# A change to a kernel

A Trainium2 kernel in raw Bass. Each change is traced through the code before it is run; then its result is given, and at the end why.

## The inputs

From the reference program:

~~~python
kernel_name = 'mk_gnn_resnorm_d1_gnn_r8_ba2033'
_drawn_inputs = setup_inputs
def setup_inputs(seed: int=0):
    np.random.seed(seed)
    _w = jnp.asarray
    def _rec_inputs():
        import jax
        import jax.numpy as jnp
        _gk = jax.random.key(seed)
        x = -0.000202 + 1 * jax.random.normal(jax.random.fold_in(_gk, 1), (6250, 128), jnp.float32)
        _s = jax.random.randint(jax.random.fold_in(_gk, 2), (100000,), 0, 6250, jnp.int32)
        _d = jax.random.randint(jax.random.fold_in(_gk, 3), (100000,), 0, 6250, jnp.int32)
        _loop = jnp.arange(6250, dtype=jnp.int32)
        src = jnp.concatenate([_s, _d, _loop])
        dst = jnp.concatenate([_d, _s, _loop])
        _o = jnp.argsort(dst, stable=True)
        src = src[_o]
        dst = dst[_o]
        edge_type_8 = jax.random.randint(jax.random.fold_in(_gk, 12), (206250,), 0, 8, jnp.int32)
        return (x, src, dst, edge_type_8)
    x, src, dst, edge_type_8 = _rec_inputs()
    def _L0_gnn_setup():
        import jax, jax.numpy as jnp
        import numpy as np
        N_NODES = 6250
        N_EDGES = 80000
        D_FEAT = 128
        NUM_RELS = 8
        EPS = 0.0
        key = jax.random.key(seed)
        k_feat, k_w, k_et, k_src, k_dst = jax.random.split(key, 5)
        feat = jax.random.normal(k_feat, (N_NODES, D_FEAT), dtype=jnp.float32)
        W = jax.random.normal(k_w, (NUM_RELS, D_FEAT, D_FEAT), dtype=jnp.float32) * 0.05
        etypes = jax.random.randint(k_et, (N_EDGES,), 0, NUM_RELS, dtype=jnp.int32)
        src = jax.random.randint(k_src, (N_EDGES,), 0, N_NODES, dtype=jnp.int32)
        dst = jax.random.randint(k_dst, (N_EDGES,), 0, N_NODES, dtype=jnp.int32)
        return {'feat': feat, 'W': W, 'etypes': etypes, 'src': src, 'dst': dst}
    _L0_gnn_all = _L0_gnn_setup()
    _L0_gnn_in = {k: v for k, v in _L0_gnn_all.items() if k in ('W',)}
    del _L0_gnn_all
    return {'x': x, 'src': src, 'dst': dst, 'edge_type_8': edge_type_8, 'L0_gnn_W': _L0_gnn_in['W']}
def setup_inputs(seed=0):
    import zlib
    import numpy as np
    out = dict(_drawn_inputs(seed))
    spreads = {}
    factors = {}
    for name, (base, spread) in spreads.items():
        noise = np.random.default_rng([zlib.crc32(name.encode()), seed]).standard_normal(out[name].shape)
        drawn = base * np.exp(spread * noise) if base else spread * noise
        out[name] = jnp.asarray(drawn.astype(out[name].dtype))
    for name, factor in factors.items():
        out[name] = (out[name] * factor).astype(out[name].dtype)
    return out
~~~

## The kernel

This version passes the check below. Parts that the changes do not touch are left out, as marked.

~~~python
import concourse.bass as bass
from concourse import mybir
from contextlib import ExitStack
FP32 = mybir.dt.float32
BF16 = mybir.dt.bfloat16
I32 = mybir.dt.int32
I16 = mybir.dt.int16
ALU = mybir.AluOpType
ACT = mybir.ActivationFunctionType
AX = mybir.AxisListType
EPS = 1e-5
P = 128
CH = 4
GE = CH * P
WIN = 24
SLOTS = 8
TURN = 16
QUART = 4
PARTS = 3
BANK = 512
PAD_DST = 32767
def build(nc, x, src, dst, etype, W, out):
    N, D = x.shape
    E = src.shape[0]
    R = W.shape[0]
    KEYS = WIN * R
    GROUPS = -(-E // GE)
    BLOCKS = -(-GROUPS // P)
    FULL = E // GE - (BLOCKS - 1) * P
    TAIL = E - (E // GE) * GE
    TURNS = GROUPS // (TURN + 1)
    DENSE = TURNS
    GATHERED = GROUPS - DENSE
    REST = GATHERED - TURNS * TURN
    ROUNDS = GATHERED // SLOTS
    assert REST == 3 * QUART and GATHERED - ROUNDS * SLOTS == QUART and TAIL > 0
    NODE_WINS = -(-N // BANK)
    ACC = NODE_WINS * BANK
    TILES = -(-N // P)
    LAST = N - (TILES - 1) * P
    PER = BANK // D
    BATCHES = -(-TILES // PER)
    SPLITS = 7
    ST = TILES // SPLITS
    assert ACC >= N + WIN and ST * SPLITS == TILES
    KEY_END = R * N
    assert (PAD_DST - N) * R > KEY_END and PAD_DST >= ACC
    CUTS = [0, 13, 25, 37, TILES]
    PIECES = len(CUTS) - 1
    WIDE = max(b - a for a, b in zip(CUTS, CUTS[1:]))
    SLOT_PIECES = [[n] for n in range(14)] + [[14, 15], []]
    ctx = ExitStack()
    with ctx:
        def sb(name, shape, dt=FP32):
            return ctx.enter_context(nc.sbuf_tensor(name, shape, dt))
        def ps(name):
            return ctx.enter_context(nc.psum_tensor(name, [P, BANK], FP32))
        def sem(name):
            return ctx.enter_context(nc.semaphore(name))
        acc = sb("acc", [D, ACC])
# ... lines 61 to 66 left out
        COLS = BLOCKS * P * CH
# ... lines 68 to 75 left out
        key_t = sb("key_t", [P, COLS])
        typ_t = sb("typ_t", [P, COLS], I16)
        dst_t = sb("dst_t", [P, COLS], I16)
        bases = sb("bases", [1, GROUPS], I32)
        W_sb = sb("W_sb", [D, R, D])
        x_parts = sb("x_parts", [P, TILES, PARTS, D], BF16)
        iota = sb("iota", [P, R * P])
# ... lines 83 to 87 left out
        ones = sb("ones", [P, 1])
        src_slot = sb("src_slot", [P, SLOTS + 1, CH], I32)
        rows = sb("rows", [P, SLOTS, CH, D])
        rows_d = sb("rows_d", [P, CH, D])
        src_b = sb("src_b", [P, 2, P], I32)
        node1h = sb("node1h", [P, 2, WIDE, P], BF16)
        onehot = sb("onehot", [P, QUART + 1, CH, KEYS])
        z_sb = sb("z_sb", [D, 2, R, QUART + 1, WIN])
        far_key = sb("far_key", [P, GE])
        lowest = sb("lowest", [P, BLOCKS])
        highest = sb("highest", [P, BLOCKS])
        low_high = sb("low_high", [P, 2])
        far = sb("far", [P, 1])
        flag = sb("flag", [1, 1], I32)
# ... lines 102 to 108 left out
        p_const = ps("p_const")
        key_iota = p_const[:, 0:KEYS]
        tile_nodes = p_const[:, BANK // 2:BANK // 2 + TILES]
        p_flag = p_const[0:1, BANK - 1:BANK]
        p_turn = [ps("p_turn0"), ps("p_turn1")]
        p_z = [ps("p_z0"), ps("p_z1")]
        p_zd = ps("p_zd")[:, 0:KEYS]
        p_h = [ps("p_h0"), ps("p_h1")]
        p_y = [p_turn[0], p_turn[1], p_z[0], p_z[1]]
        src_in = [sem(f"src_in{b}") for b in range(BLOCKS)]
        dst_typ_in = [sem(f"dst_typ_in{b}") for b in range(BLOCKS)]
        bases_in = sem("bases_in")
# ... lines 121 to 126 left out
        const_in_psum = sem("const_in_psum")
# ... lines 128 to 133 left out
        turned_out = sem("turned_out")
        far_parts = sem("far_parts")
        far_counted = sem("far_counted")
        far_summed = sem("far_summed")
        flag_ready = sem("flag_ready")
# ... lines 139 to 149 left out
        z_ready = sem("z_ready")
        z_copied = sem("z_copied")
        h_ready = sem("h_ready")
        added = sem("added")
# ... lines 154 to 175 left out
        stored = [sem(f"stored{i}") for i in range(4)]
        def is0(k):
            return isinstance(k, int) and k == 0
        def pos(k, s):
            return s if is0(k) else k * (TURN + 1) + (s - 1 + (s >= QUART))
        def pos_d(k):
            return k * (TURN + 1) + (QUART - 1)
        def through(k, q):
            return k * (TURN + 1) + QUART * (q + 1)
        def two_back(k, q):
            return (k, q - 2) if q >= 2 else (k - 1, q + 2)
        def n_stores(i, upto):
            n = 0
            for b in range(i, upto, 4):
                t0, t1 = b * PER, min(TILES, (b + 1) * PER)
                whole = min(t1, N // P)
                n += (whole > t0) + (whole < t1)
            return n
        block = ctx.enter_context(nc.Block())
        @block.sync
        def _(sp):
            def load(dram, into, b, done):
                n = P if b < BLOCKS - 1 else FULL
                e0 = b * P * GE
                sp.dma_start(into[0:n, b, :], dram[e0:e0 + n * GE].rearrange("(g e) -> g e", e=GE)).then_inc(done, 16)
                if b == BLOCKS - 1:
                    sp.dma_start(into[n:n + 1, b, 0:TAIL],
                                 dram[e0 + n * GE:E].rearrange("(g e) -> g e", g=1)).then_inc(done, 16)
            load(src, src_raw, 0, src_in[0])
            load(dst, dst_raw, 0, dst_typ_in[0])
            load(etype, typ_raw, 0, dst_typ_in[0])
            sp.wait_ge(pads_set, 3)
            for b in range(1, BLOCKS):
                load(src, src_raw, b, src_in[b])
                load(dst, dst_raw, b, dst_typ_in[b])
                load(etype, typ_raw, b, dst_typ_in[b])
            sp.dma_start(bases[0:1, 0:GROUPS - 1],
                         dst[0:(GROUPS - 1) * GE].rearrange("(o g e) -> o g e", o=1, e=GE)[:, :, 0],
                         allow_slow_non_contiguous=True).then_inc(bases_in, 16)
            sp.dma_start(bases[0:1, GROUPS - 1:GROUPS],
                         dst[(GROUPS - 1) * GE:(GROUPS - 1) * GE + 1].rearrange("(o g) -> o g", o=1)).then_inc(bases_in, 16)
            sp.dma_start(W_sb[:, :, :], W.rearrange("r i o -> i r o")).then_inc(w_in, 16)
            sp.wait_ge(x_pad, 1)
            sp.dma_start(x_f[:, 0:TILES - 1, :],
                         x[0:(TILES - 1) * P, :].rearrange("(t p) d -> p t d", p=P)).then_inc(x_in, 16)
            sp.dma_start(x_f[0:LAST, TILES - 1, :], x[(TILES - 1) * P:N, :]).then_inc(x_in, 16)
            def spread_src(k):
                for j in range(CH):
                    if not (isinstance(k, int) and j < 2):
                        sp.wait_ge(node1h_ready, (k - 1) * (CH * PIECES) + (j - 1) * PIECES)
                    sp.dma_start(src_b[:, j % 2, :],
                                 src[bass.ds(k * GE + j * P, P)].rearrange("(o e) -> o e", o=1).to_broadcast([P, P])
                                 ).then_inc(src_b_in[j % 2], 16)
# ... lines 229 to 243 left out
        def _(pool):
# ... lines 245 to 252 left out
            def gather(into, slot, done):
                for j in range(CH):
                    pool.indirect_dma_start(into[:, j, :], None, x[:, :],
                                            bass.IndirectOffsetOnAxis(ap=src_slot[:, slot, j:j + 1], axis=0)).then_inc(done, 16)
            pool.wait_ge(turned_out, 1)
            for s in range(SLOTS):
                pool.wait_ge(idx_ready[s], 1)
                gather(rows[:, s, :, :], s, landed[s])
            gather(rows_d, SLOTS, landed_d)
            with pool.Fori(2, ROUNDS + 1) as k:
                for s in range(SLOTS):
                    pool.wait_ge(turned_out, 1)
                    pool.wait_ge(idx_ready[s], k)
                    gather(rows[:, s, :, :], s, landed[s])
            for s in range(QUART):
                pool.wait_ge(idx_ready[s], ROUNDS + 1)
                gather(rows[:, s, :, :], s, landed[s])
            pool.wait_ge(flag_ready, 1)
            with pool.If(pool.value_load(flag[0:1, 0:1]) > 0):
                with pool.Fori(1, GROUPS + 1) as g1:
                    pool.wait_ge(turned_out, 1)
                    pool.wait_ge(st_idx, g1)
                    gather(rows[:, 0, :, :], 0, st_landed)
        @block.scalar
        def _(act):
            for b in range(BLOCKS):
                act.wait_ge(src_in[b], 16 if b < BLOCKS - 1 else 32)
                nc.scalar.copy(src_f[:, b, :], src_raw[:, b, :]).then_inc(src_cast, 1)
                for q, table in enumerate((src_t, key_t, typ_t, dst_t)):
                    n = 4 * b + q
                    act.wait_ge(turned, n + 1)
                    nc.scalar.copy(table[:, b * GE:(b + 1) * GE].rearrange("p (g j) -> p g j", j=CH),
                                   p_turn[n % 2][:, :].rearrange("p (j g) -> p g j", j=CH)).then_inc(turned_out, 1)
                    if n == 0:
                        act.wait_ge(turned_out, 1)
                        nc.scalar.copy(src_slot[:, SLOTS, :], src_t[:, 0:CH])
                        for s in range(SLOTS):
                            nc.scalar.copy(src_slot[:, s, :], src_t[:, (DENSE + s) * CH:(DENSE + s + 1) * CH]
                                           ).then_inc(idx_ready[s], 1)
                        act.wait_ge(iota_ready, 4)
                        nc.scalar.copy(key_iota, iota[:, 0:KEYS]).then_inc(const_in_psum, 1)
                        nc.scalar.copy(tile_nodes, nodes_of[:, :]).then_inc(const_in_psum, 1)
            def quarter(k, q, refill=True, n=QUART):
                for i in range(n):
                    s = q * QUART + i
                    act.wait_ge(z_ready, pos(k, s) + 1)
                    if i == 0 and not (is0(k) and q < 2):
                        act.wait_ge(h_ready, 4 * k + (q - 1))
                    nc.scalar.copy(z_sb[:, q % 2, :, i, :],
                                   p_z[s % 2][:, 0:KEYS].rearrange("p (d r) -> p r d", r=R)).then_inc(z_copied, 1)
                    if refill:
                        g = k * TURN + (DENSE + s + SLOTS)
                        nc.scalar.copy(src_slot[:, s % SLOTS, :], src_t[:, bass.ds(g * CH, CH)]
                                       ).then_inc(idx_ready[s % SLOTS], 1)
                    if is0(k):
                        split(s)
                if q == 0 and not is0(k):
                    act.wait_ge(z_ready, pos_d(k) + 1)
                    nc.scalar.copy(z_sb[:, 0, :, QUART, :],
                                   p_zd.rearrange("p (d r) -> p r d", r=R)).then_inc(z_copied, 1)
            def split(s):
                i = s - 4
                if 0 <= i < SPLITS:
                    act.wait_ge(x_in, 32)
                    nc.scalar.copy(x_parts[:, i * ST:(i + 1) * ST, 0, :], x_f[:, i * ST:(i + 1) * ST, :]).then_inc(x_hi, 1)
                i = s - 5
                if 0 <= i < SPLITS:
                    act.wait_ge(x_less_hi, i + 1)
                    nc.scalar.copy(x_parts[:, i * ST:(i + 1) * ST, 1, :], x_f[:, i * ST:(i + 1) * ST, :]).then_inc(x_mid, 1)
            for q in range(4):
                quarter(0, q)
            with act.Fori(1, TURNS) as k:
                for q in range(4):
                    quarter(k, q)
            quarter(TURNS, 0)
            quarter(TURNS, 1, refill=False)
            quarter(TURNS, 2, refill=False)
            act.wait_ge(far_summed, 1)
            nc.scalar.copy(flag[0:1, 0:1], p_flag).then_inc(flag_ready, 1)
            act.wait_ge(flag_ready, 1)
            with act.If(act.value_load(flag[0:1, 0:1]) > 0):
                def stray_group(g):
                    if not isinstance(g, int):
                        act.wait_ge(st_z_ready, g * CH)
                    nc.scalar.copy(src_slot[:, 0, :], src_t[:, bass.ds(g * CH, CH)]).then_inc(st_idx, 1)
                    for j in range(CH):
                        act.wait_ge(st_z_ready, g * CH + (j + 1))
                        for h in range(2):
                            last = nc.scalar.copy(st_z[:, 4 * h:4 * h + 4, :],
                                                  p_turn[h][:, :].rearrange("p (r e) -> p r e", e=P))
                        last.then_inc(st_z_copied, 1)
                        act.wait_ge(st_m_ready, g * CH + (j + 1))
                        nc.scalar.copy(st_msg[:, j, :], p_z[0][:, 0:D]).then_inc(st_m_copied, 1)
# ... lines 346 to 348 left out
            def deviations(b):
                t0, t1 = b * PER, min(TILES, (b + 1) * PER)
                n = min(P, N - t0 * P)
                act.wait_ge(aggregated, t1)
                nc.scalar.activation(std[0:n, t0:t1], mean_var[0:n, t0:t1, 1], ACT.Sqrt,
                                     bias=eps[0:n, 0:1], scale=1.0).then_inc(std_known, 1)
# ... lines 355 to 369 left out
        def _(dve):
# ... lines 371 to 388 left out
            def look_for_strays():
                for b in range(BLOCKS):
                    if b >= 1:
                        dve.wait_ge(far_parts, 3 * b)
                    nc.vector.scalar_tensor_tensor(far_key[:, :], key_f[:, b, :], float(KEY_END), key_f[:, b, :],
                                                   ALU.is_lt, ALU.mult).then_inc(far_parts, 1)
                    nc.vector.tensor_reduce(lowest[:, b:b + 1], key_f[:, b, :], AX.X, ALU.min).then_inc(far_parts, 1)
                    dve.wait_ge(far_parts, 3 * b + 2)
                    nc.vector.tensor_reduce(highest[:, b:b + 1], far_key[:, :], AX.X, ALU.max).then_inc(far_parts, 1)
                dve.wait_ge(far_parts, 3 * BLOCKS)
                nc.vector.tensor_reduce(low_high[:, 0:1], lowest[:, :], AX.X, ALU.min).then_inc(far_parts, 1)
                nc.vector.tensor_reduce(low_high[:, 1:2], highest[:, :], AX.X, ALU.max).then_inc(far_parts, 1)
                dve.wait_ge(far_parts, 3 * BLOCKS + 2)
                nc.vector.tensor_scalar(far[:, :], low_high[:, 0:1], 0.0, None, ALU.is_lt).then_inc(far_parts, 1)
                dve.wait_ge(far_parts, 3 * BLOCKS + 3)
                nc.vector.scalar_tensor_tensor(far[:, :], low_high[:, 1:2], float(KEYS), far[:, :],
                                               ALU.is_ge, ALU.add).then_inc(far_counted, 1)
            def build_onehot(g, i):
                kt = key_t[:, bass.ds(g * CH, CH)]
                nc.vector.tensor_tensor(onehot[:, i, :, :], key_iota.unsqueeze(1).to_broadcast([P, CH, KEYS]),
                                        kt.unsqueeze(2).to_broadcast([P, CH, KEYS]), ALU.is_equal).then_inc(onehot_ready, 1)
            def add_window(g, at, quarter_n, half, i, first=False):
                base = dve.value_load(bases[0:1, bass.ds(g, 1)], min_val=0, max_val=N - 1)
                if not first:
                    dve.wait_ge(added, at)
                dve.wait_ge(h_ready, quarter_n + 1)
                window = acc[:, bass.ds(base, WIN)]
                nc.vector.tensor_tensor(window, window, p_h[half][:, i * WIN:(i + 1) * WIN], ALU.add).then_inc(added, 1)
            def add_quarter(k, q):
                for i in range(QUART):
                    s = q * QUART + i
                    add_window(k * TURN + (DENSE + s), pos(k, s), 4 * k + q, q % 2, i, is0(k) and s == 0)
                if q == 0 and not is0(k):
                    add_window(k - 1, pos_d(k), 4 * k, 0, QUART)
            def compare_nodes(k, n):
                j, c = n // PIECES, n % PIECES
                t0, t1 = CUTS[c], CUTS[c + 1]
                if c == 0:
                    dve.wait_ge(src_b_in[j % 2], ((k - 1) * 2 + (j // 2 + 1)) * 16)
                dve.wait_ge(node1h_used, k * (CH * PIECES) + (n - 1))
                nc.vector.tensor_tensor(node1h[:, n % 2, 0:t1 - t0, :],
                                        src_b[:, j % 2, :].unsqueeze(1).to_broadcast([P, t1 - t0, P]),
                                        tile_nodes[:, t0:t1].unsqueeze(2).to_broadcast([P, t1 - t0, P]),
                                        ALU.is_equal).then_inc(node1h_ready, 1)
            def build_rows(k, j):
                dve.wait_ge(node1h_used, k * (CH * PIECES) + (j + 1) * PIECES)
                dve.wait_ge(z_ready, pos_d(k) + 1)
                nc.vector.tensor_reduce(rows_d[:, j, :], p_turn[j % 2][:, 0:PARTS * D].rearrange("p (a d) -> p d a", a=PARTS),
                                        AX.X, ALU.add).then_inc(rows_built, 1)
            def quarter(k, q, dense=True, n=QUART):
                for i in range(n):
                    s = q * QUART + i
                    if not (is0(k) and q == 0):
                        before = pos(k, s - QUART) if q else pos(k - 1, s + TURN - QUART)
                        dve.wait_ge(z_ready, before + 1)
                    build_onehot(k * TURN + (DENSE + s), i)
                    if is0(k):
                        split(s)
                    elif dense:
                        for piece in SLOT_PIECES[s]:
                            compare_nodes(k, piece)
                        if q >= 1 and i == 1:
                            build_rows(k, q - 1)
                if q == 0 and not is0(k):
                    dve.wait_ge(z_ready, pos_d(k - 1) + 1)
                    build_onehot(k - 1, QUART)
                if not (is0(k) and q < 2):
                    add_quarter(*two_back(k, q))
            def split(s):
                i = s - 8
                if 0 <= i < SPLITS:
                    dve.wait_ge(x_hi, i + 1)
                    piece = x_f[:, i * ST:(i + 1) * ST, :]
                    nc.vector.tensor_tensor(piece, piece, x_parts[:, i * ST:(i + 1) * ST, 0, :], ALU.subtract).then_inc(x_less_hi, 1)
                i = s - 9
                if 0 <= i < SPLITS:
                    dve.wait_ge(x_mid, i + 1)
                    nc.vector.tensor_tensor(x_parts[:, i * ST:(i + 1) * ST, 2, :], x_f[:, i * ST:(i + 1) * ST, :],
                                            x_parts[:, i * ST:(i + 1) * ST, 1, :], ALU.subtract).then_inc(x_split, 1)
            dve.wait_ge(turned_out, 2)
            dve.wait_ge(const_in_psum, 2)
            quarter(0, 0)
            look_for_strays()
            dve.wait_ge(turned_out, 4 * BLOCKS)
            dve.wait_ge(far_counted, 1)
            nc.vector.memset(x_f[:, TILES - 1, :], 0.0).then_inc(x_pad, 1)
            nc.vector.memset(acc[:, :], 0.0).then_inc(acc_zero, 1)
            dve.wait_ge(acc_zero, 3)
            dve.wait_ge(bases_in, 32)
            for q in range(1, 4):
                quarter(0, q)
            dve.wait_ge(added, through(0, 1))
            for b in range(BATCHES):
                n = min(PER, TILES - b * PER) * P
                if b < BATCHES - 1:
# ... lines 484 to 491 left out
                    last_add.then_inc(rows_built, CH)
            dve.wait_ge(res_added, BATCHES - 1)
            dve.wait_ge(rows_built, CH)
            with dve.Fori(1, TURNS) as k:
                for q in range(4):
                    quarter(k, q)
                build_rows(k, CH - 1)
            for q in range(3):
                quarter(TURNS, q, dense=False)
            add_quarter(TURNS, 1)
            add_quarter(TURNS, 2)
            dve.wait_ge(added, GROUPS)
            dve.wait_ge(flag_ready, 1)
            with dve.If(dve.value_load(flag[0:1, 0:1]) > 0):
                nc.vector.tensor_scalar(outside, key_t[:, :], 0.0, None, ALU.is_lt).then_inc(st_keyed, 1)
                nc.vector.tensor_scalar(stray, typ_t[:, :], float(P), pid1[:, 0:1], ALU.mult, ALU.add).then_inc(st_keyed, 1)
                dve.wait_ge(st_keyed, 2)
                nc.vector.scalar_tensor_tensor(outside, key_t[:, :], float(KEYS), outside,
                                               ALU.is_ge, ALU.add).then_inc(st_keyed, 1)
                dve.wait_ge(st_keyed, 3)
                nc.vector.tensor_tensor(stray, stray, outside, ALU.mult).then_inc(st_keyed, 1)
                dve.wait_ge(st_keyed, 4)
                nc.vector.tensor_scalar(stray, stray, -1.0, None, ALU.add).then_inc(st_keyed, 1)
                dve.wait_ge(st_keyed, 5)
                def stray_group(g):
                    first = isinstance(g, int)
                    for j in range(CH):
                        if not (first and j == 0):
                            dve.wait_ge(st_z_ready, g * CH + j)
                        nc.vector.tensor_tensor(st_key1h, iota[:, :],
                                                stray[:, bass.ds(g * CH + j, 1)].to_broadcast([P, R * P]),
                                                ALU.is_equal).then_inc(st_onehot, 1)
                    if not first:
                        dve.wait_ge(st_added, g * NODE_WINS)
                        dve.wait_ge(st_dstep, g * NODE_WINS)
                    nc.vector.tensor_copy(st_dst[:, :], dst_t[:, bass.ds(g * CH, CH)]).then_inc(st_keyed, 1)
                    with dve.Fori(0, NODE_WINS) as w:
                        n = g * NODE_WINS + w
                        dve.wait_ge(st_keyed, g + 6)
                        nc.vector.tensor_tensor(st_dst1h,
                                                iota[:, 0:BANK].unsqueeze(1).to_broadcast([P, CH, BANK]),
                                                st_dst[:, :].unsqueeze(2).to_broadcast([P, CH, BANK]),
                                                ALU.is_equal).then_inc(st_win, 1)
                        dve.wait_ge(st_win, n + 1)
                        nc.vector.tensor_scalar(st_dst[:, :], st_dst[:, :], float(-BANK), None,
                                                ALU.add).then_inc(st_dstep, 1)
                        dve.wait_ge(st_dstep, n + 1)
                        dve.wait_ge(st_sum, n + 1)
                        nodes = acc[:, bass.ds(w * BANK, BANK)]
                        nc.vector.tensor_tensor(nodes, nodes, p_z[1][:, :], ALU.add).then_inc(st_added, 1)
# ... lines 542 to 555 left out
            def finish(b):
                t0, t1 = b * PER, min(TILES, (b + 1) * PER)
                n = min(P, N - t0 * P)
                dve.wait_ge(std_known, b + 1)
                nc.vector.reciprocal(rstd[0:n, t0:t1], std[0:n, t0:t1]).then_inc(rstd_known, 1)
                dve.wait_ge(rstd_known, b + 1)
                nc.vector.scalar_tensor_tensor(shift[0:n, t0:t1], mean_var[0:n, t0:t1, 0], -1.0, rstd[0:n, t0:t1],
                                               ALU.mult, ALU.mult).then_inc(norm_known, 1)
# ... lines 564 to 569 left out
        def _(pe):
            pe.wait_ge(ident_ready, 2)
            for b in range(BLOCKS):
                for q, listed in enumerate((src_f, key_f, typ_f, dst_f)):
# ... lines 574 to 580 left out
                    for j in range(CH):
                        last = nc.tensor.transpose(p_turn[n % 2][:, j * P:(j + 1) * P], listed[:, b, j * P:(j + 1) * P],
                                                   ident[:, :])
                    last.then_inc(turned, 1)
            def sums(k, s):
                at = pos(k, s)
                pe.wait_ge(landed[s % SLOTS], (k * 2 + (s // SLOTS + 1)) * (16 * CH))
                pe.wait_ge(onehot_ready, at + 1)
                if not (is0(k) and s < 2):
                    pe.wait_ge(z_copied, (pos(k, s - 2) if s >= 2 else pos(k - 1, s + TURN - 2)) + 1)
                for j in range(CH):
                    last = nc.tensor.matmul(p_z[s % 2][:, 0:KEYS], rows[:, s % SLOTS, j, :], onehot[:, s % QUART, j, :],
                                            start=(j == 0), stop=(j == CH - 1))
                last.then_inc(z_ready, 1)
            def sums_dense(k):
                pe.wait_ge(landed_d, 16 * CH)
                pe.wait_ge(rows_built, k * CH)
                pe.wait_ge(onehot_ready, pos_d(k) + 1)
                pe.wait_ge(z_copied, pos_d(k - 1) + 1)
                for j in range(CH):
                    last = nc.tensor.matmul(p_zd, rows_d[:, j, :], onehot[:, QUART, j, :],
                                            start=(j == 0), stop=(j == CH - 1))
                last.then_inc(z_ready, 1)
            def products(k, q):
                n = QUART + (q == 0 and not is0(k))
                pe.wait_ge(z_copied, through(k, q))
                if not (is0(k) and q < 2):
                    pe.wait_ge(added, through(*two_back(k, q)))
                for r in range(R):
                    last = nc.tensor.matmul(p_h[q % 2][:, 0:n * WIN], W_sb[:, r, :],
                                            z_sb[:, q % 2, r, 0:n, :].rearrange("p i d -> p (i d)"),
                                            start=(r == 0), stop=(r == R - 1))
                last.then_inc(h_ready, 1)
            def dense_piece(k, n):
                j, c = n // PIECES, n % PIECES
                at = (k - 1) * (CH * PIECES) + n
                pe.wait_ge(node1h_ready, at + 1)
                if c == 0:
                    if j < 2:
                        pe.wait_ge(res_added, BATCHES - 1)
                    pe.wait_ge(rows_built, k * CH + (j - 1))
                for t in range(CUTS[c], CUTS[c + 1]):
                    last = nc.tensor.matmul(p_turn[j % 2][:, 0:PARTS * D], node1h[:, n % 2, t - CUTS[c], :],
                                            x_parts[:, t, :, :].rearrange("p a d -> p (a d)"),
                                            start=(t == 0), stop=(t == TILES - 1))
                last.then_inc(node1h_used, 1)
            def turn(k, quarters=4, dense=True):
                for q in range(quarters):
                    for s in range(q * QUART, (q + 1) * QUART):
                        sums(k, s)
                        if s == QUART - 1 and not is0(k):
                            sums_dense(k)
                        if dense and not is0(k):
                            for piece in SLOT_PIECES[s]:
                                dense_piece(k, piece)
                    if q >= 1:
                        products(k, q - 1)
                    elif not is0(k):
                        products(k - 1, 3)
            pe.wait_ge(w_in, 16)
            turn(0)
            pe.wait_ge(x_split, SPLITS)
            for b in range(BATCHES):
                if b >= 2:
                    pe.wait_ge(res_added, b - 1)
                for i in range(min(PER, TILES - b * PER)):
# ... lines 647 to 649 left out
                if b < BATCHES - 1:
                    last.then_inc(res_ready, 1)
                else:
                    last.then_inc(node1h_used, CH * PIECES)
            with pe.Fori(1, TURNS) as k:
                turn(k)
            turn(TURNS, quarters=3, dense=False)
            products(TURNS, 2)
            pe.wait_ge(far_counted, 1)
            pe.wait_ge(const_in_psum, 2)
            nc.tensor.matmul(p_flag, far[:, :], ones[:, :], start=True, stop=True).then_inc(far_summed, 1)
            pe.wait_ge(flag_ready, 1)
            with pe.If(pe.value_load(flag[0:1, 0:1]) > 0):
                def stray_group(g):
                    pe.wait_ge(st_landed, (g + 1) * (16 * CH))
                    for j in range(CH):
                        pe.wait_ge(st_onehot, g * CH + (j + 1))
                        for h in range(2):
                            last = nc.tensor.matmul(p_turn[h][:, :], rows[:, 0, j, :], st_key1h[:, h * BANK:(h + 1) * BANK],
                                                    start=True, stop=True)
                        last.then_inc(st_z_ready, 1)
                        pe.wait_ge(st_z_copied, g * CH + (j + 1))
                        if j >= 1:
                            pe.wait_ge(st_m_copied, g * CH + j)
                        for r in range(R):
                            last = nc.tensor.matmul(p_z[0][:, 0:D], st_z[:, r, :], W_sb[:, r, :],
                                                    start=(r == 0), stop=(r == R - 1))
                        last.then_inc(st_m_ready, 1)
                    with pe.Fori(0, NODE_WINS) as w:
                        pe.wait_ge(st_m_copied, (g + 1) * CH)
                        pe.wait_ge(st_win, g * NODE_WINS + w + 1)
                        for j in range(CH):
                            last = nc.tensor.matmul(p_z[1][:, :], st_msg[:, j, :], st_dst1h[:, j, :],
                                                    start=(j == 0), stop=(j == CH - 1))
                        last.then_inc(st_sum, 1)
# ... lines 685 to 697 left out
def kernel(x, src, dst, edge_type_8, L0_gnn_W):
# ... lines 699 to 703 left out
    for name, a in (("x", x), ("src", src), ("dst", dst), ("edge_type", edge_type_8), ("W", L0_gnn_W)):
        a = np.ascontiguousarray(a)
        arrays[f"in_{name}"] = a
        args.append(nc.dram_tensor(f"in_{name}", a.shape, mybir.dt.from_np(a.dtype), kind="ExternalInput").ap())
    args.append(nc.dram_tensor("out_0", arrays["in_x"].shape, FP32, kind="ExternalOutput").ap())
# ... lines 709 to 711 left out
~~~

## The check

Each version is built for the chip and then run in the instruction-level simulator with its race detector on. The run must end, and the outputs must be finite and agree with the reference within bounds. A version can fail by a data race, a semaphore race, a deadlock, NaN or inf, wrong values, a read of memory that it has not written, or a refusal by the build. The simulator fills memory that was never written with NaN and refuses most reads of bytes that still belong to an earlier tile.

## Change 1, to the kernel above

~~~diff
--- before.py
+++ after.py
@@ -13,9 +13,11 @@
 CH = 4
 GE = CH * P
 WIN = 24
-SLOTS = 8
-TURN = 16
-QUART = 4
+SLOTS = 7
+TURN = 14
+LOT = 7
+LOTS = TURN // LOT
+DAT = 3
 PARTS = 3
 BANK = 512
 PAD_DST = 32767
@@ -33,7 +35,11 @@
     GATHERED = GROUPS - DENSE
     REST = GATHERED - TURNS * TURN
     ROUNDS = GATHERED // SLOTS
-    assert REST == 3 * QUART and GATHERED - ROUNDS * SLOTS == QUART and TAIL > 0
+    REST_SLOTS = GATHERED - ROUNDS * SLOTS
+    REST_LOTS = [min(LOT, REST - n) for n in range(0, REST, LOT)]
+    BASE0 = -DENSE % 4
+    assert TURNS * TURN + SLOTS <= GATHERED
+    assert len(REST_LOTS) >= 2 and REST_SLOTS > 0 and TAIL > 0 and LOTS % 2 == 0
     NODE_WINS = -(-N // BANK)
     ACC = NODE_WINS * BANK
     TILES = -(-N // P)
@@ -48,7 +54,8 @@
     CUTS = [0, 13, 25, 37, TILES]
     PIECES = len(CUTS) - 1
     WIDE = max(b - a for a, b in zip(CUTS, CUTS[1:]))
-    SLOT_PIECES = [[n] for n in range(14)] + [[14, 15], []]
+    SLOT_PIECES = [[0], [1], [2], [3], [4, 5], [6], [7], [8], [9], [10, 11], [12], [13], [14, 15], []]
+    ROWS_AT = [4, 7, 10, TURN]
     ctx = ExitStack()
     with ctx:
         def sb(name, shape, dt=FP32):
@@ -76,7 +83,7 @@
         key_t = sb("key_t", [P, COLS])
         typ_t = sb("typ_t", [P, COLS], I16)
         dst_t = sb("dst_t", [P, COLS], I16)
-        bases = sb("bases", [1, GROUPS], I32)
+        bases = sb("bases", [1, BASE0 + GROUPS], I32)
         W_sb = sb("W_sb", [D, R, D])
         x_parts = sb("x_parts", [P, TILES, PARTS, D], BF16)
         iota = sb("iota", [P, R * P])
@@ -91,8 +98,8 @@
         rows_d = sb("rows_d", [P, CH, D])
         src_b = sb("src_b", [P, 2, P], I32)
         node1h = sb("node1h", [P, 2, WIDE, P], BF16)
-        onehot = sb("onehot", [P, QUART + 1, CH, KEYS])
-        z_sb = sb("z_sb", [D, 2, R, QUART + 1, WIN])
+        onehot = sb("onehot", [P, LOT + 1, CH, KEYS])
+        z_sb = sb("z_sb", [D, 2, R, LOT + 1, WIN])
         far_key = sb("far_key", [P, GE])
         lowest = sb("lowest", [P, BLOCKS])
         highest = sb("highest", [P, BLOCKS])
@@ -109,11 +116,11 @@
         p_const = ps("p_const")
         key_iota = p_const[:, 0:KEYS]
         tile_nodes = p_const[:, BANK // 2:BANK // 2 + TILES]
-        p_flag = p_const[0:1, BANK - 1:BANK]
         p_turn = [ps("p_turn0"), ps("p_turn1")]
         p_z = [ps("p_z0"), ps("p_z1")]
         p_zd = ps("p_zd")[:, 0:KEYS]
         p_h = [ps("p_h0"), ps("p_h1")]
+        p_flag = p_turn[0][0:1, BANK - 1:BANK]
         p_y = [p_turn[0], p_turn[1], p_z[0], p_z[1]]
         src_in = [sem(f"src_in{b}") for b in range(BLOCKS)]
         dst_typ_in = [sem(f"dst_typ_in{b}") for b in range(BLOCKS)]
@@ -177,13 +184,15 @@
         def is0(k):
             return isinstance(k, int) and k == 0
         def pos(k, s):
-            return s if is0(k) else k * (TURN + 1) + (s - 1 + (s >= QUART))
+            return s if is0(k) else k * (TURN + 1) + (s - 1 + (s >= DAT))
         def pos_d(k):
-            return k * (TURN + 1) + (QUART - 1)
-        def through(k, q):
-            return k * (TURN + 1) + QUART * (q + 1)
+            return k * (TURN + 1) + (DAT - 1)
+        def through(k, q, n=LOT):
+            return k * (TURN + 1) + (LOT * q + n)
         def two_back(k, q):
-            return (k, q - 2) if q >= 2 else (k - 1, q + 2)
+            return (k, q - 2) if q >= 2 else (k - 1, q + LOTS - 2)
+        def in_first_lots(k, q):
+            return is0(k) and q < 2
         def n_stores(i, upto):
             n = 0
             for b in range(i, upto, 4):
@@ -209,10 +218,10 @@
                 load(src, src_raw, b, src_in[b])
                 load(dst, dst_raw, b, dst_typ_in[b])
                 load(etype, typ_raw, b, dst_typ_in[b])
-            sp.dma_start(bases[0:1, 0:GROUPS - 1],
+            sp.dma_start(bases[0:1, BASE0:BASE0 + GROUPS - 1],
                          dst[0:(GROUPS - 1) * GE].rearrange("(o g e) -> o g e", o=1, e=GE)[:, :, 0],
                          allow_slow_non_contiguous=True).then_inc(bases_in, 16)
-            sp.dma_start(bases[0:1, GROUPS - 1:GROUPS],
+            sp.dma_start(bases[0:1, BASE0 + GROUPS - 1:BASE0 + GROUPS],
                          dst[(GROUPS - 1) * GE:(GROUPS - 1) * GE + 1].rearrange("(o g) -> o g", o=1)).then_inc(bases_in, 16)
             sp.dma_start(W_sb[:, :, :], W.rearrange("r i o -> i r o")).then_inc(w_in, 16)
             sp.wait_ge(x_pad, 1)
@@ -264,7 +273,7 @@
                     pool.wait_ge(turned_out, 1)
                     pool.wait_ge(idx_ready[s], k)
                     gather(rows[:, s, :, :], s, landed[s])
-            for s in range(QUART):
+            for s in range(REST_SLOTS):
                 pool.wait_ge(idx_ready[s], ROUNDS + 1)
                 gather(rows[:, s, :, :], s, landed[s])
             pool.wait_ge(flag_ready, 1)
@@ -292,43 +301,42 @@
                         act.wait_ge(iota_ready, 4)
                         nc.scalar.copy(key_iota, iota[:, 0:KEYS]).then_inc(const_in_psum, 1)
                         nc.scalar.copy(tile_nodes, nodes_of[:, :]).then_inc(const_in_psum, 1)
-            def quarter(k, q, refill=True, n=QUART):
+            def copy_lot(k, q, n=LOT, refill=LOT):
                 for i in range(n):
-                    s = q * QUART + i
+                    s = q * LOT + i
                     act.wait_ge(z_ready, pos(k, s) + 1)
-                    if i == 0 and not (is0(k) and q < 2):
-                        act.wait_ge(h_ready, 4 * k + (q - 1))
+                    if i == 0 and not in_first_lots(k, q):
+                        act.wait_ge(h_ready, LOTS * k + (q - 1))
                     nc.scalar.copy(z_sb[:, q % 2, :, i, :],
                                    p_z[s % 2][:, 0:KEYS].rearrange("p (d r) -> p r d", r=R)).then_inc(z_copied, 1)
-                    if refill:
+                    if i < refill:
                         g = k * TURN + (DENSE + s + SLOTS)
                         nc.scalar.copy(src_slot[:, s % SLOTS, :], src_t[:, bass.ds(g * CH, CH)]
                                        ).then_inc(idx_ready[s % SLOTS], 1)
                     if is0(k):
                         split(s)
-                if q == 0 and not is0(k):
-                    act.wait_ge(z_ready, pos_d(k) + 1)
-                    nc.scalar.copy(z_sb[:, 0, :, QUART, :],
-                                   p_zd.rearrange("p (d r) -> p r d", r=R)).then_inc(z_copied, 1)
+                    elif s == DAT - 1:
+                        act.wait_ge(z_ready, pos_d(k) + 1)
+                        nc.scalar.copy(z_sb[:, 0, :, LOT, :],
+                                       p_zd.rearrange("p (d r) -> p r d", r=R)).then_inc(z_copied, 1)
             def split(s):
-                i = s - 4
+                i = s - 3
                 if 0 <= i < SPLITS:
                     act.wait_ge(x_in, 32)
                     nc.scalar.copy(x_parts[:, i * ST:(i + 1) * ST, 0, :], x_f[:, i * ST:(i + 1) * ST, :]).then_inc(x_hi, 1)
-                i = s - 5
+                i = s - 4
                 if 0 <= i < SPLITS:
                     act.wait_ge(x_less_hi, i + 1)
                     nc.scalar.copy(x_parts[:, i * ST:(i + 1) * ST, 1, :], x_f[:, i * ST:(i + 1) * ST, :]).then_inc(x_mid, 1)
-            for q in range(4):
-                quarter(0, q)
-            with act.Fori(1, TURNS) as k:
-                for q in range(4):
-                    quarter(k, q)
-            quarter(TURNS, 0)
-            quarter(TURNS, 1, refill=False)
-            quarter(TURNS, 2, refill=False)
+            for q in range(LOTS):
+                copy_lot(0, q)
             act.wait_ge(far_summed, 1)
             nc.scalar.copy(flag[0:1, 0:1], p_flag).then_inc(flag_ready, 1)
+            with act.Fori(1, TURNS) as k:
+                for q in range(LOTS):
+                    copy_lot(k, q)
+            for q, n in enumerate(REST_LOTS):
+                copy_lot(TURNS, q, n, refill=max(0, min(LOT, GATHERED - SLOTS - TURNS * TURN - q * LOT)))
             act.wait_ge(flag_ready, 1)
             with act.If(act.value_load(flag[0:1, 0:1]) > 0):
                 def stray_group(g):
@@ -407,19 +415,25 @@
                 kt = key_t[:, bass.ds(g * CH, CH)]
                 nc.vector.tensor_tensor(onehot[:, i, :, :], key_iota.unsqueeze(1).to_broadcast([P, CH, KEYS]),
                                         kt.unsqueeze(2).to_broadcast([P, CH, KEYS]), ALU.is_equal).then_inc(onehot_ready, 1)
-            def add_window(g, at, quarter_n, half, i, first=False):
-                base = dve.value_load(bases[0:1, bass.ds(g, 1)], min_val=0, max_val=N - 1)
-                if not first:
-                    dve.wait_ge(added, at)
-                dve.wait_ge(h_ready, quarter_n + 1)
-                window = acc[:, bass.ds(base, WIN)]
-                nc.vector.tensor_tensor(window, window, p_h[half][:, i * WIN:(i + 1) * WIN], ALU.add).then_inc(added, 1)
-            def add_quarter(k, q):
-                for i in range(QUART):
-                    s = q * QUART + i
-                    add_window(k * TURN + (DENSE + s), pos(k, s), 4 * k + q, q % 2, i, is0(k) and s == 0)
+            def load_bases(g, n):
+                return nc.values_load_multi_w_load_instructions(
+                    bases[0:1, bass.ds(g + BASE0, n)], engines=[dve.engine], min_val=0, max_val=N - 1)[1]
+            def bases_of_lot(k, q, n=LOT):
+                of = list(load_bases(k * TURN + (DENSE + q * LOT), n))
                 if q == 0 and not is0(k):
-                    add_window(k - 1, pos_d(k), 4 * k, 0, QUART)
+                    of.insert(DAT, load_bases(k - 1, 1)[0])
+                return of
+            def add_lot(k, q, of):
+                for i, base in enumerate(of):
+                    at = (0 if is0(k) else k * (TURN + 1) - 1 + (q > 0)) + q * LOT + i
+                    mid = q == 0 and not is0(k)
+                    column = (LOT if i == DAT else i - (i > DAT)) if mid else i
+                    if not (is0(k) and at == 0):
+                        dve.wait_ge(added, at)
+                    dve.wait_ge(h_ready, LOTS * k + (q + 1))
+                    window = acc[:, bass.ds(base, WIN)]
+                    nc.vector.tensor_tensor(window, window, p_h[q % 2][:, column * WIN:(column + 1) * WIN],
+                                            ALU.add).then_inc(added, 1)
             def compare_nodes(k, n):
                 j, c = n // PIECES, n % PIECES
                 t0, t1 = CUTS[c], CUTS[c + 1]
@@ -435,39 +449,38 @@
                 dve.wait_ge(z_ready, pos_d(k) + 1)
                 nc.vector.tensor_reduce(rows_d[:, j, :], p_turn[j % 2][:, 0:PARTS * D].rearrange("p (a d) -> p d a", a=PARTS),
                                         AX.X, ALU.add).then_inc(rows_built, 1)
-            def quarter(k, q, dense=True, n=QUART):
+            def compare_lot(k, q, dense=True, n=LOT):
                 for i in range(n):
-                    s = q * QUART + i
+                    s = q * LOT + i
+                    if dense and not is0(k) and s in ROWS_AT:
+                        build_rows(k, ROWS_AT.index(s))
                     if not (is0(k) and q == 0):
-                        before = pos(k, s - QUART) if q else pos(k - 1, s + TURN - QUART)
+                        before = pos(k, s - LOT) if q else pos(k - 1, s + TURN - LOT)
                         dve.wait_ge(z_ready, before + 1)
                     build_onehot(k * TURN + (DENSE + s), i)
                     if is0(k):
                         split(s)
-                    elif dense:
+                        continue
+                    if s == DAT - 1:
+                        dve.wait_ge(z_ready, pos_d(k - 1) + 1)
+                        build_onehot(k - 1, LOT)
+                    if dense:
                         for piece in SLOT_PIECES[s]:
                             compare_nodes(k, piece)
-                        if q >= 1 and i == 1:
-                            build_rows(k, q - 1)
-                if q == 0 and not is0(k):
-                    dve.wait_ge(z_ready, pos_d(k - 1) + 1)
-                    build_onehot(k - 1, QUART)
-                if not (is0(k) and q < 2):
-                    add_quarter(*two_back(k, q))
             def split(s):
-                i = s - 8
+                i = s - 6
                 if 0 <= i < SPLITS:
                     dve.wait_ge(x_hi, i + 1)
                     piece = x_f[:, i * ST:(i + 1) * ST, :]
                     nc.vector.tensor_tensor(piece, piece, x_parts[:, i * ST:(i + 1) * ST, 0, :], ALU.subtract).then_inc(x_less_hi, 1)
-                i = s - 9
+                i = s - 7
                 if 0 <= i < SPLITS:
                     dve.wait_ge(x_mid, i + 1)
                     nc.vector.tensor_tensor(x_parts[:, i * ST:(i + 1) * ST, 2, :], x_f[:, i * ST:(i + 1) * ST, :],
                                             x_parts[:, i * ST:(i + 1) * ST, 1, :], ALU.subtract).then_inc(x_split, 1)
             dve.wait_ge(turned_out, 2)
             dve.wait_ge(const_in_psum, 2)
-            quarter(0, 0)
+            compare_lot(0, 0)
             look_for_strays()
             dve.wait_ge(turned_out, 4 * BLOCKS)
             dve.wait_ge(far_counted, 1)
@@ -475,9 +488,12 @@
             nc.vector.memset(acc[:, :], 0.0).then_inc(acc_zero, 1)
             dve.wait_ge(acc_zero, 3)
             dve.wait_ge(bases_in, 32)
-            for q in range(1, 4):
-                quarter(0, q)
-            dve.wait_ge(added, through(0, 1))
+            for q in range(1, LOTS):
+                compare_lot(0, q)
+                if q >= 2:
+                    add_lot(0, q - 2, bases_of_lot(0, q - 2))
+            if LOTS > 2:
+                dve.wait_ge(added, through(0, LOTS - 3))
             for b in range(BATCHES):
                 n = min(PER, TILES - b * PER) * P
                 if b < BATCHES - 1:
@@ -492,17 +508,28 @@
                     last_add.then_inc(rows_built, CH)
             dve.wait_ge(res_added, BATCHES - 1)
             dve.wait_ge(rows_built, CH)
-            with dve.Fori(1, TURNS) as k:
-                for q in range(4):
-                    quarter(k, q)
-                build_rows(k, CH - 1)
-            for q in range(3):
-                quarter(TURNS, q, dense=False)
-            add_quarter(TURNS, 1)
-            add_quarter(TURNS, 2)
+            def turn(k):
+                for q in range(LOTS):
+                    compare_lot(k, q)
+                    if q == LOTS - 1:
+                        build_rows(k, CH - 1)
+                    back = two_back(k, q)
+                    add_lot(*back, bases_of_lot(*back))
+            turn(1)
+            with dve.Fori(2, TURNS) as k:
+                turn(k)
+            for q, n in enumerate(REST_LOTS):
+                compare_lot(TURNS, q, dense=False, n=n)
+                back = two_back(TURNS, q)
+                add_lot(*back, bases_of_lot(*back))
+            ends = [(TURNS, q) for q in range(len(REST_LOTS))][-2:]
+            of_ends = [bases_of_lot(*e, REST_LOTS[e[1]]) for e in ends]
+            dve.wait_ge(flag_ready, 1)
+            strays = dve.value_load(flag[0:1, 0:1])
+            for e, of in zip(ends, of_ends):
+                add_lot(*e, of)
             dve.wait_ge(added, GROUPS)
-            dve.wait_ge(flag_ready, 1)
-            with dve.If(dve.value_load(flag[0:1, 0:1]) > 0):
+            with dve.If(strays > 0):
                 nc.vector.tensor_scalar(outside, key_t[:, :], 0.0, None, ALU.is_lt).then_inc(st_keyed, 1)
                 nc.vector.tensor_scalar(stray, typ_t[:, :], float(P), pid1[:, 0:1], ALU.mult, ALU.add).then_inc(st_keyed, 1)
                 dve.wait_ge(st_keyed, 2)
@@ -589,7 +616,7 @@
                 if not (is0(k) and s < 2):
                     pe.wait_ge(z_copied, (pos(k, s - 2) if s >= 2 else pos(k - 1, s + TURN - 2)) + 1)
                 for j in range(CH):
-                    last = nc.tensor.matmul(p_z[s % 2][:, 0:KEYS], rows[:, s % SLOTS, j, :], onehot[:, s % QUART, j, :],
+                    last = nc.tensor.matmul(p_z[s % 2][:, 0:KEYS], rows[:, s % SLOTS, j, :], onehot[:, s % LOT, j, :],
                                             start=(j == 0), stop=(j == CH - 1))
                 last.then_inc(z_ready, 1)
             def sums_dense(k):
@@ -598,17 +625,18 @@
                 pe.wait_ge(onehot_ready, pos_d(k) + 1)
                 pe.wait_ge(z_copied, pos_d(k - 1) + 1)
                 for j in range(CH):
-                    last = nc.tensor.matmul(p_zd, rows_d[:, j, :], onehot[:, QUART, j, :],
+                    last = nc.tensor.matmul(p_zd, rows_d[:, j, :], onehot[:, LOT, j, :],
                                             start=(j == 0), stop=(j == CH - 1))
                 last.then_inc(z_ready, 1)
-            def products(k, q):
-                n = QUART + (q == 0 and not is0(k))
-                pe.wait_ge(z_copied, through(k, q))
-                if not (is0(k) and q < 2):
+            def products(k, q, n=LOT):
+                with_dense = q == 0 and not is0(k)
+                pe.wait_ge(z_copied, through(k, q, n))
+                if not in_first_lots(k, q):
                     pe.wait_ge(added, through(*two_back(k, q)))
+                m = LOT + 1 if with_dense else n
                 for r in range(R):
-                    last = nc.tensor.matmul(p_h[q % 2][:, 0:n * WIN], W_sb[:, r, :],
-                                            z_sb[:, q % 2, r, 0:n, :].rearrange("p i d -> p (i d)"),
+                    last = nc.tensor.matmul(p_h[q % 2][:, 0:m * WIN], W_sb[:, r, :],
+                                            z_sb[:, q % 2, r, 0:m, :].rearrange("p i d -> p (i d)"),
                                             start=(r == 0), stop=(r == R - 1))
                 last.then_inc(h_ready, 1)
             def dense_piece(k, n):
@@ -624,22 +652,26 @@
                                             x_parts[:, t, :, :].rearrange("p a d -> p (a d)"),
                                             start=(t == 0), stop=(t == TILES - 1))
                 last.then_inc(node1h_used, 1)
-            def turn(k, quarters=4, dense=True):
-                for q in range(quarters):
-                    for s in range(q * QUART, (q + 1) * QUART):
+            def turn(k, sizes=(LOT,) * LOTS, dense=True):
+                for q, n in enumerate(sizes):
+                    for s in range(q * LOT, q * LOT + n):
+                        if s == q * LOT + 1 and not (is0(k) and q == 0):
+                            products(*((k, q - 1) if q else (k - 1, LOTS - 1)))
                         sums(k, s)
-                        if s == QUART - 1 and not is0(k):
+                        if is0(k):
+                            continue
+                        if s == DAT - 1:
                             sums_dense(k)
-                        if dense and not is0(k):
+                        if dense:
                             for piece in SLOT_PIECES[s]:
                                 dense_piece(k, piece)
-                    if q >= 1:
-                        products(k, q - 1)
-                    elif not is0(k):
-                        products(k - 1, 3)
             pe.wait_ge(w_in, 16)
             turn(0)
+            pe.wait_ge(far_counted, 1)
+            pe.wait_ge(turned_out, 4 * BLOCKS)
+            nc.tensor.matmul(p_flag, far[:, :], ones[:, :], start=True, stop=True).then_inc(far_summed, 1)
             pe.wait_ge(x_split, SPLITS)
+            pe.wait_ge(flag_ready, 1)
             for b in range(BATCHES):
                 if b >= 2:
                     pe.wait_ge(res_added, b - 1)
@@ -651,15 +683,13 @@
                     last.then_inc(res_ready, 1)
                 else:
                     last.then_inc(node1h_used, CH * PIECES)
-            with pe.Fori(1, TURNS) as k:
+            turn(1)
+            with pe.Fori(2, TURNS) as k:
                 turn(k)
-            turn(TURNS, quarters=3, dense=False)
-            products(TURNS, 2)
-            pe.wait_ge(far_counted, 1)
-            pe.wait_ge(const_in_psum, 2)
-            nc.tensor.matmul(p_flag, far[:, :], ones[:, :], start=True, stop=True).then_inc(far_summed, 1)
-            pe.wait_ge(flag_ready, 1)
-            with pe.If(pe.value_load(flag[0:1, 0:1]) > 0):
+            strays = pe.value_load(flag[0:1, 0:1])
+            turn(TURNS, sizes=REST_LOTS, dense=False)
+            products(TURNS, len(REST_LOTS) - 1, REST_LOTS[-1])
+            with pe.If(strays > 0):
                 def stray_group(g):
                     pe.wait_ge(st_landed, (g + 1) * (16 * CH))
                     for j in range(CH):
~~~

### Trace

1. The diff in order:
- Constants: `SLOTS` 8→7, `TURN` 16→14, `LOT = 7`, `LOTS = 2`, `DAT = 3`.
- Asserts: `REST_SLOTS`, `REST_LOTS` and `BASE0` are new.
- `SLOT_PIECES` is regrouped and `ROWS_AT` is added.
- SBUF: `bases` is padded. `onehot` and `z_sb` grow, `rows` and `src_slot` shrink.
- PSUM: `p_flag` moves from the `p_const` bank to `p_turn[0]`.
- `pos`, `pos_d`, `through` and `two_back` are recast, and `in_first_lots` is new.
- SP: the `bases` destinations shift by `BASE0`.
- Pool: the tail loop runs over `REST_SLOTS`.
- Scalar: `copy_lot` replaces `quarter`. The split offsets become `s - 3` and `s - 4`. The flag copy moves ahead of the loop.
- Vector: `load_bases`, `add_lot` and `compare_lot` are new. The split offsets become `s - 6` and `s - 7`. Turn 1 is peeled, and the flag load comes earlier.
- Tensor: onehot indices use `LOT`. `products` moves to the second slot of a lot. The flag matmul moves after `turn(0)`, with `turned_out` replacing the `const_in_psum` wait. Turn 1 is peeled.

2. Constants. E = 206250 and GE = 512, so GROUPS = 403, BLOCKS = 4, FULL = 18 and TAIL = 426. TURNS = 403 // 15 = 26 and GATHERED = 377. REST = 377 - 364 = 13, so REST_LOTS = [7, 6]. ROUNDS = 53 and REST_SLOTS = 6. BASE0 = -26 % 4 = 2. The assert `TURNS * TURN + SLOTS <= GATHERED` reads 371 <= 377, and LOTS is even. `SLOT_PIECES` has 14 entries covering pieces 0 to 15. All asserts hold.

3. Space. `onehot` goes from 15360 to 24576 bytes, `z_sb` from 7680 to 12288, and `rows` from 16384 to 14336. The net is about +11.5 KiB per partition. The declarations at the omitted lines 61 to 75 and 102 to 108 prevent a total. The printed buffers alone come to 153428 bytes, under the 208 KiB that the Trainium skill's page "SBUF — State Buffer" gives as usable, so they show no overflow.

4. Does the gather ring still count correctly? Group s of turn k waits for `landed[s % SLOTS]` at (2k + s // 7 + 1) * 64, and TURN is two rounds of 7. In the last turn the refill is min(7, 377 - 7 - 364) = 6 for q = 0 and 0 for q = 1. Slots 0 to 5 therefore reach idx_ready = 1 + 52 + 1 = 54 = ROUNDS + 1, and slot 6 reaches 53. Pool asks for exactly those values, so the ring agrees.

5. Do the `added` positions match the order of z? For k = 1, q = 0: at = 14 + i, with i = 3 being the dense window in column 7. pos(1,0) = 14, pos_d(1) = 17 and pos(1,3) = 18. For q = 1: at = 15 - 1 + 1 + 7 = 22 = pos(1,7). `through(1, 0)` = 22 and `through(1, 1)` = 29. The last lot ends at 26 * 15 + 7 + 6 = 403 = GROUPS. The numbering agrees. `p_h` uses 8 * 24 = 192 columns, within its bank.

6. Is the new place of `p_flag` safe? The matmul waits for `turned_out, 4 * BLOCKS` = 16, which means every scalar copy out of `p_turn` has finished. PE writes `p_y[0]`, which is the same bank, only after `pe.wait_ge(flag_ready, 1)`, and the scalar read comes before that increment. Both sides of the bank are closed.

7. What must happen before `far_counted`? Vector runs `compare_lot(0, 0)` and only then `look_for_strays()`. Next come the waits on `turned_out` and `far_counted`, and then `nc.vector.memset(x_f[:, TILES - 1, :], 0.0).then_inc(x_pad, 1)`. With LOT = 7, the first call runs s = 0 to 6, where it formerly ran s = 0 to 3. k is the integer 0, so each s takes `build_onehot` and then `if is0(k): split(s)`.

8. Does any of those splits wait? For s = 0 to 5, `i = s - 6` is negative. At s = 6, i = 0, and `0 <= i < SPLITS` holds with SPLITS = 7. Vector therefore executes `dve.wait_ge(x_hi, 1)`. In the passing code `i = s - 8` with s at most 3 never reached this branch before the memset.

9. Who raises `x_hi`? The printed increment is in scalar's `split`, at s = 3 (i = 0). It is preceded by `act.wait_ge(x_in, 32)`. `x_in` is raised by the two SP loads of x into `x_f`, and those stand behind `sp.wait_ge(x_pad, 1)`. The printed increment of `x_pad` is the vector memset of step 7, which comes later in vector's own stream than the wait of step 8.

10. The cycle is thus: vector at s = 6 needs `x_hi`, scalar at s = 3 needs `x_in`, SP needs `x_pad`, and vector must pass s = 6 to raise `x_pad`. The Trainium skill's page "VectorE: DVE Perf Modes" speaks of waits the sequencer handles, and its memory page on PSUM says the vector queue is strict FIFO. The later memset therefore cannot overtake the wait. No timing opens the cycle.

11. Could another increment of `x_pad` in omitted lines break it? Vector lines 371 to 388 are left out. The printed memset is what fills the pad, and the printed code offers no other source. The verdict rests on the printed chain.

12. What do the other engines do meanwhile? Scalar copies z for s = 0 to 3 and stops inside `split(3)`. `z_copied` stays at 4. PE can form sums up to s = 5, since s = 6 needs `z_copied` at 5, and it then stops. Pool has issued its first gathers and runs out of `idx_ready` increments. Everything halts.

13. The remaining places. Scalar's `s - 3` and `s - 4`, for s up to 13, cover all seven splits, and so do vector's `s - 6` and `s - 7`. `build_rows` at slots 4, 7 and 10 follows pieces 3, 7 and 10/11. For j = 2 the rows need piece 11, which is issued at slot 9, so the order holds. The early base load precedes `flag_ready` harmlessly, because `bases_in` was already awaited. `values_load_multi_w_load_instructions` is a builder call whose rules the Trainium skill does not say, so a small risk of refusal remains there.

14. Weighing. The ring, position and bank changes close by their counts. The wait on `x_hi` in the first lot, ahead of the vector engine's own `x_pad` increment, is met on every schedule and before any output exists. The forecast is that the run stops with vector, scalar and SP waiting on one another.

Verdict before the run: it deadlocks (chance of passing: 4 in 100).

### Result

The version deadlocked.

~~~text
DeadlockException: Deadlock detected!
simulate(): machine quiescent with 45 timeline(s) still parked — deadlock:
  core 0 I-1050: parked on SemWait { wait: SyncWait { sync_type: semaphore, id: 129, ant_name: Some("x_hi"), wait_mode: sem_ge_imm, wait_value: Some(1), wait_reg: None }, receive_overhead_ns: 7 }
  core 0 I-2979: parked on SemWait { wait: SyncWait { sync_type: semaphore, id: 152, ant_name: Some("z_copied"), wait_mode: sem_ge_imm, wait_value: Some(5), wait_reg: None }, receive_overhead_ns: 29 }
[cut]
~~~

## Trying a fix

Steps 7 to 10 found it: the wait on `x_hi` for 1 is vector's at s = 6, ahead of its own `x_pad` memset. The wait on `z_copied` for 5 is the tensor engine's before s = 6, as step 12 counted. The rest of the message is cut.

~~~diff
--- before.py
+++ after.py
@@ -469,5 +469,5 @@
                             compare_nodes(k, piece)
             def split(s):
-                i = s - 6
+                i = s - 7
                 if 0 <= i < SPLITS:
                     dve.wait_ge(x_hi, i + 1)
~~~

The first subtraction now falls at s = 7, after the memset, and s = 7 to 13 still cover seven pieces. The new risk is both vector steps of piece i in one slot: scalar answers with `x_mid` at its slot i + 4, whose sums and one-hots need nothing later from vector. Counts of `x_split`, `z_copied`, `added` and `rows_built` agree in the printed code; faults hidden in later turns or left-out lines remain possible. Chance of passing: 85 in 100.

The patched version passed the check.

The pass confirms that the cycle through `x_pad` is gone and that nothing it hid stops the check; the patched version was not run on a chip. The patch cures the fault with no added wait. It gives up one slot of stagger: vector's subtraction and third-part step of a piece now share a slot. Calling `compare_lot(0, 0)` after the `x_f` memset is another place, untested.

## Why change 1 failed

The deciding rule is from the code: an engine must not wait on an event that needs its own later instruction. Before the change, the first lot ended at s = 3 and `i = s - 8` kept every such wait behind the memset. A chip would hang too, by the strict queue order that step 10 names (not run on a chip).

The trace in hindsight. The forecast was right. Steps 8 to 10 decided it, and step 12 predicted the second parked wait.

Step 3 is false: "The printed buffers alone come to 153428 bytes". The declarations printed, at the new shapes, sum to 153608 bytes. The conclusion there is unchanged.

Step 11 rested on the printed chain where vector lines are left out; the deadlock, and the pass of the patched version, agree with it. Step 13's doubt that the builder might refuse `values_load_multi_w_load_instructions` is settled: the simulation was reached.

To carry over. When a change lengthens a first loop or lowers a stage offset, list the waits that now fall before a semaphore increment later in the same engine's stream, and follow each through the other engines back to that increment.
